# A change to a kernel

A Trainium2 kernel in raw Bass. Each change is traced through the code before it is run; then its result is given, and at the end why.

## The inputs

From the reference program:

~~~python
kernel_name = 'mk_decoder_preln_d2_seqx_r8_3070c4'
~~~

The reference program's inputs, by name, type and shape:

~~~text
x: float32 [4, 256, 256]
ctx_1024: float32 [4, 256, 128]
fside_BxSx2_0: float32 [4, 256, 2]
L0_attn_w_qkv: float32 [768, 256]
L0_attn_b_qkv: float32 [768]
L0_attn_w_out: float32 [256, 256]
L0_attn_b_out: float32 [256]
L0_xattn_Wq: float32 [128, 128]
L0_xattn_bq: float32 [128]
L0_xattn_Wk: float32 [128, 128]
L0_xattn_bk: float32 [128]
L0_ffn_weight1: bfloat16 [704, 256]
L0_ffn_weight2: bfloat16 [704, 256]
L0_ffn_weight3: bfloat16 [256, 704]
L1_attn_W_in: float32 [3080, 256]
L1_attn_conv_w: float32 [2560, 4]
L1_attn_conv_b: float32 [2560]
L1_attn_A: float32 [8]
L1_attn_D: float32 [8]
L1_attn_dt_bias: float32 [8]
L1_attn_norm_weight: float32 [512]
L1_attn_W_out: float32 [256, 512]
L1_xattn_Wq: float32 [256, 256]
L1_xattn_Wkv: float32 [128, 512]
L1_xattn_Wout: float32 [256, 256]
L1_xattn_bout: float32 [256]
L1_ffn_ln1_w: float32 [256]
L1_ffn_ln2_w: float32 [256]
L1_ffn_Wq: float32 [256, 4096]
L1_ffn_Wk: float32 [256, 512]
L1_ffn_Wv: float32 [256, 512]
L1_ffn_Wo: float32 [4096, 256]
L1_ffn_Wr: float32 [256, 32]
L1_ffn_expert_bias: float32 [32]
L1_ffn_Wg: float32 [32, 256, 128]
L1_ffn_Wu: float32 [32, 256, 128]
L1_ffn_Wd: float32 [32, 128, 256]
L1_ffn_Wsg: float32 [256, 128]
L1_ffn_Wsu: float32 [256, 128]
L1_ffn_Wsd: float32 [128, 256]
~~~

## The kernel

This version passes the check below. Parts that the changes do not touch are left out, as marked.

~~~python
from contextlib import ExitStack
import concourse.bass as bass
from concourse import mybir
F32 = mybir.dt.float32
BF16 = mybir.dt.bfloat16
F32R = mybir.dt.float32r
ALU = mybir.AluOpType
ACT = mybir.ActivationFunctionType
AX = mybir.AxisListType
P = 128
B = 4
S = 256
D = 256
T = B * S
NT = T // P
KD = D // P
# ... lines 17 to 29 left out
        self.ident = self.sb("ident", [P, P])
        self.ones_row = self.sb("ones_row", [1, P])
        self.minus_half = self.sb("minus_half", [P, 64])
        self.ps = ctx.enter_context(nc.psum_tensor("ps", [P, 8, BANK], F32))
    def sb(self, name, shape, dt=F32, ctx=None):
        return (ctx or self.ctx).enter_context(self.nc.sbuf_tensor(name, shape, dt))
# ... lines 36 to 42 left out
class Norm:
    def __init__(self, core, name, ctx, src, banks, rms=False, out=None, outT=None, weight=None):
        self.core, self.src, self.banks, self.rms, self.weight = core, src, banks, rms, weight
# ... lines 46 to 87 left out
    def tensor(self, e):
        for pair in range(NT // 2):
            e.wait_ge(self.s_n, 2 * pair + 2)
            if pair >= 2:
                e.wait_ge(self.s_T, pair - 1)
            bank = self.core.ps[:, self.banks[pair % 2], :].rearrange("p (k t) -> p k t", k=KD)
# ... lines 94 to 98 left out
    def scalar(self, e):
        for pair in range(NT // 2):
            e.wait_ge(self.s_turned, pair + 1)
            bank = self.core.ps[:, self.banks[pair % 2], :].rearrange("p (k t) -> p k t", k=KD)
            if self.weight is None:
                e.activation(self.outT[:, :, pair * S:(pair + 1) * S], bank, ACT.Copy).then_inc(self.s_T, 1)
            else:
                for k in range(KD):
                    ins = e.activation(self.outT[:, k, pair * S:(pair + 1) * S], bank[:, k, :], ACT.Copy,
                                       scale=self.weight[:, k:k + 1])
                ins.then_inc(self.s_T, 1)
    def wait_T(self, e, pairs=NT // 2):
        e.wait_ge(self.s_T, pairs)
def small_head_attention(core, tag, nh, w, io, rope):
    nc, ps = core.nc, core.ps
# ... lines 114 to 127 left out
    S_BANK, T_BANK, AV_BANK, G_BANK, RING_BANK = 0, 2, 4, 5, 6
# ... lines 129 to 132 left out
    for at in range(FIRST, LAST):
# ... lines 134 to 149 left out
    with ExitStack() as ctx:
        sb = lambda n, s, dt=F32: core.sb(tag + n, s, dt, ctx)
# ... lines 152 to 164 left out
        rest = sb("rest", [P, 2, 2 * D])
# ... lines 166 to 177 left out
        s_round = sem("ring_filled")
        s_raw = [sem("raw_q"), sem("raw_k")]
        s_hi = [sem("high_q"), sem("high_k")]
        s_rest = [sem("rest_q"), sem("rest_k")]
# ... lines 182 to 190 left out
        if rope:
# ... lines 192 to 196 left out
            part = sb("part", [P, 2, 2, 2 * D])
# ... lines 198 to 207 left out
        heads = lambda a: a.rearrange("p (a c) -> p a c", c=hd)
        bank = lambda r: ps[:, RING_BANK + r % 2, :]
        def emptied(what):
            kind, i = what[0], what[1]
# ... lines 212 to 246 left out
        def _(e):
            e.tensor_copy(ident16[:], core.ident[:]).then_inc(s_id, 1)
            for b in range(B):
                pair = slice(2 * b, 2 * b + 2)
                e.wait_ge(s_mv, 2 * b + 2)
                e.tensor_scalar(ve[:, pair], mv[:, pair, 1], LN_EPS, None, ALU.add).then_inc(s_ve, 1)
                e.wait_ge(s_ve, b + 1)
                e.tensor_tensor(rstd[:, pair], ve[:, pair], core.minus_half[:, 0:2], ALU.pow).then_inc(s_rstd, 1)
# ... lines 255 to 270 left out
            for b in range(B):
                if rope:
                    for m in range(2):
                        e.wait_ge(s_ro[m], 3 * (b + 1))
                        if b >= 1:
                            e.wait_ge(s_rest[m], b)
                        e.tensor_tensor(raw[:, m, :], part[:, m, 0, :], part[:, m, 1, :], ALU.add).then_inc(s_raw[m], 1)
                for m in range(2):
                    copies(b, m)
                if b == 0:
                    e.wait_ge(s_n, NT)
                    e.wait_ge(s_late, 32)
                    for t in range(NT):
                        ins = e.tensor_tensor(core.x[:, t, :], core.x[:, t, :], bo[:], ALU.add)
                    ins.then_inc(s_bo, 1)
        @block.tensor
        def _(e):
# ... lines 288 to 340 left out
            def turn_maxima(c):
# ... lines 342 to 345 left out
                mm.then_inc(s_round, 1)
            def turn(b, what, ready):
# ... lines 348 to 354 left out
                mm.then_inc(s_round, 1)
            def project(b, what, weights, blocks, of):
# ... lines 357 to 362 left out
                mm.then_inc(s_round, 1)
            def stack(b, m, c):
# ... lines 365 to 374 left out
                mm.then_inc(s_round, 1)
# ... lines 376 to 419 left out
        def _(e):
# ... lines 421 to 427 left out
            def copy_group(u):
# ... lines 429 to 431 left out
                e.activation(attG[:, u % 2, :], ps[:, AV_BANK, 0:S], ACT.Copy).then_inc(s_gc, 1)
            def copy_maxima(c):
                r = rounds["max", c]
                e.wait_ge(s_round, r + 1)
                if c >= 2:
                    e.wait_ge(s_row, 16 * HG * (c - 1))
                e.activation(nmaxT[:, c % 2, :], bank(r).bitcast(BF16)[0:4 * CU, 0:S], ACT.Copy).then_inc(s_mT, 1)
            def copy_turned(b, what, done):
                r = rounds[what, b]
                e.wait_ge(s_round, r + 1)
                e.activation(normT[:, :, b * S:(b + 1) * S], bank(r).rearrange("p (k t) -> p k t", k=KD),
                             ACT.Copy).then_inc(done, 1)
            def high(b, m):
                e.wait_ge(s_raw[m], b + 1)
                if b >= PB:
                    e.wait_ge(s_round, rounds["stack", b - PB, m, 3] + 1)
                e.activation(place(b, m, 0), heads(raw[:, m, :]), ACT.Copy).then_inc(s_hi[m], 1)
            def middle(b, m):
                e.wait_ge(s_rest[m], b + 1)
                e.activation(place(b, m, (3, 1)[m]), heads(rest[:, m, :]), ACT.Copy).then_inc(s_mid[m], 1)
            def copy_stack(b, c):
                r = rounds["stack", b, 0, c]
                e.wait_ge(s_round, r + 1)
                out = bank(r).bitcast(BF16).rearrange("p (g t) -> p g t", g=4)
                e.activation(stacks[0][0:HG * PITCH, 4 * c:4 * c + 4, b * S:(b + 1) * S], out[0:HG * PITCH],
                             ACT.Copy).then_inc(s_stk[0], 1)
# ... lines 458 to 486 left out
        def _(e):
# ... lines 488 to 517 left out
            def take(b, m):
                r = rounds["qk"[m], b]
                e.wait_ge(s_round, r + 1)
# ... lines 521 to 532 left out
                else:
                    bias = (bq, bk)[m][:, None, :].to_broadcast([P, 2, D])
                    both = lambda a: a.rearrange("p (j n) -> p j n", j=2)
# ... lines 536 to 539 left out
                    else:
                        e.wait_ge(s_b, 48)
                        e.tensor_tensor(both(raw[:, 1, :]), both(bank(r)), bias, ALU.add).then_inc(s_raw[1], 1)
            def remainder(b, m):
                e.wait_ge(s_hi[m], b + 1)
                e.tensor_tensor(heads(rest[:, m, :]), heads(raw[:, m, :]), place(b, m, 0),
                                ALU.subtract).then_inc(s_rest[m], 1)
# ... lines 547 to 550 left out
            def take_values(b):
                r = rounds["v", b]
                e.wait_ge(s_round, r + 1)
# ... lines 554 to 556 left out
                of = bank(r).rearrange("p (k h c) -> p k h c", k=2, c=hd)
                if rope:
                    e.tensor_copy(out, of).then_inc(s_vc, 1)
                else:
                    e.wait_ge(s_b, 48)
                    e.tensor_tensor(out, of, bv[:].rearrange("p (h c) -> p h c", c=hd)[:, None, :, :]
                                    .to_broadcast([P, 2, nh, hd]), ALU.add).then_inc(s_vc, 1)
            def copy_stack(b, c):
                r = rounds["stack", b, 1, c]
                e.wait_ge(s_round, r + 1)
# ... lines 567 to 569 left out
            def add(b):
                r = rounds["out", b]
                e.wait_ge(s_round, r + 1)
                e.wait_ge(s_bo, 1)
                e.tensor_tensor(core.x[:, 2 * b:2 * b + 2, :], core.x[:, 2 * b:2 * b + 2, :],
                                bank(r).rearrange("p (j n) -> p j n", j=2), ALU.add).then_inc(s_add, 1)
# ... lines 576 to 582 left out
            if rope:
                e.wait_ge(s_pos, 16)
                arg = turns[:].rearrange("p n t (c i m) -> p n t c i m", c=2, i=2)
                for i in range(2):
                    for m in range(2):
                        f = ROPE_BASE ** (-i / 2)
                        e.tensor_scalar(arg[:, 0, :, :, i, m], pos[:], f, PI / 2, ALU.mult, ALU.add)
                        ins = e.tensor_scalar(arg[:, 1, :, :, i, m], pos[:], (2 * m - 1) * f, None, ALU.mult)
                ins.then_inc(s_rt, 1)
# ... lines 592 to 630 left out
def stage_cross_0(core, d):
    nc, ps = core.nc, core.ps
    with ExitStack() as ctx:
        sb = lambda n, s, dt=F32: core.sb("x0_" + n, s, dt, ctx)
# ... lines 635 to 656 left out
        def _(e):
# ... lines 658 to 672 left out
            def turn(b):
# ... lines 674 to 676 left out
                bank = ps[:, 4 + b % 2, :].rearrange("p (k q) -> p k q", k=2)
# ... lines 678 to 711 left out
        def _(e):
# ... lines 713 to 718 left out
            def normalise(b):
# ... lines 720 to 724 left out
                for j in range(2):
                    ins = e.tensor_scalar(attn[:, b % 2, j * S:(j + 1) * S], prob[:, b % 2, j * S:(j + 1) * S],
                                          rinv[:, b, j:j + 1], None, ALU.mult)
                ins.then_inc(s_an, 1)
# ... lines 729 to 747 left out
FF = 704
FT = (FF + P - 1) // P
NB = 64
NSB = 32
NG = D * FF // (NB * NSB)
# ... lines 753 to 760 left out
class Nf4:
    def __init__(self, core, ctx, dram):
        sb = lambda n, s, dt=BF16: core.sb("nf4_" + n, s, dt, ctx)
        self.core, self.dram = core, dram
# ... lines 765 to 773 left out
        self.rows = sb("rows", [P, KD, 33], F32)
# ... lines 775 to 780 left out
        self.ones = sb("ones", [NG, NG], F32)
# ... lines 782 to 820 left out
    def gpsimd(self, e):
        e.memset(self.ones[:], 1.0).then_inc(self.s_ones, 1)
        e.tensor_copy(self.ident16[:], self.core.ident[:]).then_inc(self.s_ones, 1)
    def banks(self, m):
        return (4, 4, 3)[m], (4 * NG, 4 * NG, BANK)[m]
    def tensor(self, e, mean_bank):
        ps, ident = self.core.ps, self.core.ident
# ... lines 828 to 881 left out
    def scalar_copies(self, e, m, mean_bank):
        e.wait_ge(self.s_packT, 1 if m < 2 else 2)
        if m < 2:
            of = self.core.ps[0:96, mean_bank, 0:2 * NG].rearrange("p (m g) -> p m g", m=2)
            out = self.turnedU, self.turnedU16
        else:
            of = self.core.ps[0:33, 3, 0:D]
            out = self.turnedD, self.turnedD16
        for tile in out:
            e.activation(tile[:], of, ACT.Copy).then_inc(self.s_copied, 1)
    def scalar_spread(self, e, m):
        n, width = self.banks(m)
        e.wait_ge(self.s_spread, m + 1)
        e.activation(self.spread[m][:], self.core.ps[:, 0:n, 0:width], ACT.Copy).then_inc(self.s_spreadc, 1)
    def vector_scalers(self, e, bank):
        n = 0
        def step(ins):
            nonlocal n
            n += 1
            ins.then_inc(self.s_step, 1)
# ... lines 902 to 949 left out
def stage_ffn_0(core, d):
    nc, ps = core.nc, core.ps
    with ExitStack() as ctx:
        sb = lambda n, s, dt=F32: core.sb("f0_" + n, s, dt, ctx)
# ... lines 954 to 970 left out
        rest = FF - full * P
        size = lambda f: P if f < full else rest
# ... lines 973 to 1014 left out
        def _(e):
            norm.scalar(e)
            norm.wait_T(e)
            e.activation(xH[:], norm.outT[:], ACT.Copy).then_inc(s_xh, 1)
# ... lines 1019 to 1022 left out
            for m in range(2):
                e.wait_ge(nf4.s_w, m + 1)
                e.activation(upT[m][:].rearrange("p k f -> p (k f)"), nf4.back[m][:].rearrange("p c n -> p (c n)"),
                             ACT.Copy).then_inc(s_wc, 1)
            nf4.scalar_spread(e, 2)
            e.wait_ge(nf4.s_w, 3)
            e.activation(downT[:].rearrange("p f n -> p (f n)"), nf4.back[2][:].rearrange("p c n -> p (c n)"),
                         ACT.Copy).then_inc(s_wc, 1)
            for i in range(2 * FT + 1):
# ... lines 1032 to 1037 left out
                if i >= 1:
                    half, f, n = (i - 1) // FT, (i - 1) % FT, size((i - 1) % FT)
                    e.wait_ge(s_h, i)
                    e.activation(hH[0:n, f, half * BANK:(half + 1) * BANK], h[0:n, (i - 1) % 2, :],
                                 ACT.Copy).then_inc(s_hh, 1)
# ... lines 1043 to 1066 left out
NHM = 8
HM = 64
DI = NHM * HM
NST = 128
CONV = DI + 2 * NHM * NST
CT = CONV // P
XT = DI // P
TAPS = 4
def stage_mamba_1(core, d):
    nc, ps = core.nc, core.ps
    ORDER = []
    for c in range(CT):
        ORDER.append(("conv", c))
# ... lines 1080 to 1086 stand in the diff
    with ExitStack() as ctx:
        sb = lambda n, s, dt=F32: core.sb("m1_" + n, s, dt, ctx)
        sem = lambda n: core.sem("m1_" + n)
        stats, mv = sb("ln_stats", [P, NT, 6]), sb("ln_mv", [P, NT, 2])
        ve, rstd = sb("ln_ve", [P, NT]), sb("ln_rstd", [P, NT])
        normed, lnT = sb("normed", [P, 4, D]), sb("ln_T", [P, KD, T])
        win = sb("win", [P, KD, DI + CONV + NHM])
        wo = sb("wo", [P, XT, D])
        conv_w, conv_b = sb("conv_w", [P, CT, TAPS]), sb("conv_b", [P, CT])
        bias_row, a_row = sb("bias_row", [P, NHM]), sb("a_row", [P, NHM])
        d_col, nw = sb("d_col", [P, XT]), sb("nw", [P, XT])
        tri, after, ones = sb("tri", [P, 2 * P]), sb("after", [P, P]), sb("ones", [P, P], F32R)
        afterR = sb("after_r", [P, P], F32R)
        mask16, ident16 = sb("mask16", [P, P], BF16), sb("ident16", [P, P], BF16)
        halves, pick = sb("halves", [P, 32]), sb("pick", [NHM, PAIRS, P])
        raw, dt, mag, log1p = (sb(n, [P, NT * NHM]) for n in ("dt_raw", "dt", "mag", "log1p"))
        a_dt = sb("a_dt", [P, NT, NHM])
        aH, aL = sb("a_high", [P, NT, NHM], F32R), sb("a_low", [P, NT, NHM], F32R)
        rest = sb("rest", [P, B, NHM])
        acc = sb("acc", [P, 2, T])
# ... lines 1107 to 1113 stand in the diff
        growA = room[:, 0:1024].rearrange("p (r j l) -> p r j l", r=2, j=2)
        growB = room[:, 1024:1536].rearrange("p (r j l) -> p r j l", r=2, j=2)
        mixA = room[:, 1536:2560].rearrange("p (r j l) -> p r j l", r=2, j=2)
        mixB = room[:, 2560:3072].rearrange("p (r j l) -> p r j l", r=2, j=2)
        y = room[:, 3072:5120].rearrange("p (r q l) -> p r q l", r=2, q=PAIRS)
        yn = room[:, 5120:6144].rearrange("p (q l) -> p q l", q=PAIRS)
        sq = acc[:].rearrange("p r (q l) -> p r q l", q=PAIRS)
        s_small, s_wx, s_wb, s_wc, s_wz = (sem(n) for n in ("small_in", "w_x_in", "w_b_in", "w_c_in", "w_z_in"))
        s_const, s_late = sem("constants_in"), sem("late_in")
        s_set, s_round = sem("ident16_set"), sem("constants_rounded")
        s_st, s_mv, s_ve, s_rstd, s_n, s_tn, s_T = (sem("ln_" + n) for n in (
            "stats", "moments", "variances", "rstds", "normed", "pair_turned", "pair_T"))
        s_pj, s_t3, s_cv, s_si, s_sz = (sem(n) for n in ("channels", "first_tap", "taps", "channels_silu", "z_silu"))
        s_dt, s_dtv, s_al = sem("dt_product"), sem("dt_step"), sem("a_low")
        s_xt, s_xd = sem("x_turned"), sem("x_scaled")
        s_rest, s_restc = sem("rest_product"), sem("rest_copied")
        s_R, s_seg, s_grow, s_cb, s_mix = (sem(n) for n in ("rows_made", "growths", "exps", "cb", "mix"))
# ... lines 1131 to 1135 left out
        X0, B0, C0, DT0 = DI, 2 * DI, 2 * DI + NHM * P, DI + CONV
        @block.sync
        def _(e):
# ... lines 1139 to 1142 left out
            e.dma_start(win[:, :, X0:B0], d["m1_winT"][:, :, X0:B0]).then_inc(s_wx, 16)
            e.dma_start(win[:, :, DT0:], d["m1_winT"][:, :, DT0:]).then_inc(s_wx, 16)
            e.dma_start(win[:, :, B0:C0], d["m1_winT"][:, :, B0:C0]).then_inc(s_wb, 16)
            e.dma_start(win[:, :, 0:X0], d["m1_winT"][:, :, 0:X0]).then_inc(s_wz, 16)
            e.dma_start(win[:, :, C0:DT0], d["m1_winT"][:, :, C0:DT0]).then_inc(s_wc, 16)
            for src, dst in (("tri", tri), ("after", after), ("mask16_causal", mask16)):
                e.dma_start(dst[:], d[src]).then_inc(s_const, 16)
# ... lines 1150 to 1152 left out
        def _(e):
            for half in range(2):
                a = slice(4 * half, 4 * half + 4)
                e.wait_ge(s_mv, 4 * half + 4)
                e.tensor_scalar(ve[:, a], mv[:, a, 1], LN_EPS, None, ALU.add).then_inc(s_ve, 1)
                e.wait_ge(s_ve, half + 1)
                e.tensor_tensor(rstd[:, a], ve[:, a], core.minus_half[:, a], ALU.pow).then_inc(s_rstd, 1)
            e.tensor_copy(ident16[:], core.ident[:]).then_inc(s_set, 1)
            e.wait_ge(s_dtv, 8)
            e.tensor_tensor(aL[:], a_dt[:], aH[:].bitcast(F32), ALU.subtract).then_inc(s_al, 1)
            e.wait_ge(s_const, 48)
            e.wait_ge(s_al, 1)
# ... lines 1165 to 1179 stand in the diff
        @block.tensor
        def _(e):
            def turn(pair):
# ... lines 1183 to 1189 stand in the diff
                                         core.ident[:])
                mm.then_inc(s_tn, 1)
            def channels(i, half):
# ... lines 1193 to 1215 stand in the diff
                    e.wait_ge(s_T, 2)
                channels(i, 0)
                if i == 0:
                    turn(2)
                    turn(3)
                    e.wait_ge(s_T, 4)
                channels(i, 1).then_inc(s_pj, 1)
                if i == DT_AT:
                    for t in range(NT):
                        for k in range(KD):
# ... lines 1226 to 1242 stand in the diff
                e.matmul(a_of[:, :, 0:P], afterR[:], R[:, r, 0, 0], start=True, stop=False, skip_group_check=True)
                e.matmul(a_of[:, :, 0:P], afterR[:], R[:, r, 1, 0], start=False, stop=False, skip_group_check=True)
                e.matmul(a_of[:, :, 0:P], mask16[:], two(ident16), start=False, stop=True, skip_group_check=True)
                e.matmul(a_of[:, :, P:S], ones[:], R[:, r, 0, 1], start=False, stop=False, skip_group_check=True)
                e.matmul(a_of[:, :, P:S], ones[:], R[:, r, 1, 1], start=False, stop=True, skip_group_check=True)
                e.matmul(b_of, afterR[:], R[:, r, 0, 1], start=True, stop=False, skip_group_check=True)
                e.matmul(b_of, afterR[:], R[:, r, 1, 1], start=False, stop=False, skip_group_check=True)
                e.matmul(b_of, mask16[:], two(ident16), start=False, stop=True, skip_group_check=True).then_inc(s_seg, 1)
            def products(n):
                b, q = n // PAIRS, n % PAIRS
# ... lines 1253 to 1261 left out
            def outputs(n):
                b, q = n // PAIRS, n % PAIRS
# ... lines 1264 to 1266 left out
                place = lambda j, a: ps[HM * j:HM * (j + 1), Y + n % 2, a]
                of = lambda j, t: xdt[:, 2 * b + t, (2 * q + j) * HM:(2 * q + j + 1) * HM]
                for j in range(2):
                    e.matmul(place(j, slice(0, S)), of(j, 0), mixA[:, n % 2, j, :], start=True, stop=False)
                for j in range(2):
                    mm = e.matmul(place(j, slice(P, S)), of(j, 1), mixB[:, n % 2, j, :], start=False, stop=True)
                mm.then_inc(s_y, 1)
            def sums(b):
                e.wait_ge(s_sq, PAIRS * (b + 1))
                if b >= 1:
                    e.wait_ge(s_yn, PAIRS * (b - 1) + 2)
                for q in range(PAIRS):
                    mm = e.matmul(ps[32 * q:32 * q + 32, NORM, 0:S], halves[:], sq[:, b % 2, q, :], start=True, stop=True)
                mm.then_inc(s_sum, 1)
            def turn_sums(b):
                e.wait_ge(s_sumc, b + 1)
                for t in range(2):
                    mm = e.transpose(ps[:, NORM, S + t * P:S + (t + 1) * P], turned[:, t * P:(t + 1) * P], core.ident[:])
                mm.then_inc(s_sumT, 1)
            def turn_rms(b):
                e.wait_ge(s_rs, b + 1)
                for t in range(2):
                    mm = e.transpose(ps[0:NHM, NORM, t * P:(t + 1) * P], rs[:, t, :], core.ident[:])
                mm.then_inc(s_rT, 1)
            def spread(b):
# ... lines 1292 to 1294 left out
                for q in range(PAIRS):
                    mm = e.matmul(ps[:, NORM + q // 2, q % 2 * S:(q % 2 + 1) * S], pick[:, q, :], rsT[:], start=True,
                                  stop=True)
                    if q % 2:
                        mm.then_inc(s_sp, 1)
            def project(b):
                e.wait_ge(s_yn, PAIRS * (b + 1))
                for t in range(2):
                    for q in range(PAIRS):
                        mm = e.matmul(ps[:, OUT, t * D:(t + 1) * D], yn[:, q, t * P:(t + 1) * P], wo[:, q, :],
                                      start=(q == 0), stop=(q == PAIRS - 1))
# ... lines 1306 to 1311 stand in the diff
                    if n == 0:
                        e.wait_ge(s_si, CT)
                    products(n)
                if n == 0:
                    e.wait_ge(s_xd, 2 * XT)
                    e.wait_ge(s_late, 80)
                    e.wait_ge(s_restc, 1)
                if 1 <= n <= N:
                    outputs(n - 1)
                b = n // PAIRS - 1
                if 0 <= b < B:
                    if n % PAIRS == 1:
                        sums(b)
                    if n % PAIRS == 2:
                        turn_sums(b)
                if 0 <= b - 1 < B:
                    if n % PAIRS == 0:
                        turn_rms(b - 1)
                        spread(b - 1)
                    if n % PAIRS == 1:
                        project(b - 1)
        @block.scalar
        def _(e):
            def silu(c):
                e.wait_ge(s_cv, 3 * (c + 1))
                out = xT[:, c, :] if c < XT else bT[:, c - XT, :] if c < XT + NHM else cT[:, c - XT - NHM, :]
# ... lines 1338 to 1349 stand in the diff
                if c >= 2:
                    e.wait_ge(s_si, c - 1)
                e.activation(acc[:, c % 2, :], both, ACT.Identity, bias=conv_b[:, c:c + 1],
                             scale=conv_w[:, c, TAPS - 1:TAPS]).then_inc(s_t3, 1)
                if c >= 1:
                    silu(c - 1)
                if c == 3:
                    e.wait_ge(s_dtv, 1)
                    e.activation(mag[:], raw[:], ACT.Abs).then_inc(s_dtv, 1)
                    e.wait_ge(s_dtv, 2)
                    e.activation(mag[:], mag[:], ACT.Exp, scale=-1.0).then_inc(s_dtv, 1)
                if c == 5:
                    e.wait_ge(s_dtv, 4)
                    e.activation(log1p[:], mag[:], ACT.Ln).then_inc(s_dtv, 1)
# ... lines 1364 to 1375 stand in the diff
                b, q, r = n // PAIRS, n % PAIRS, n % 2
                e.wait_ge(s_seg, n + 1)
                if n >= 2:
                    e.wait_ge(s_mix, 2 * (n - 1))
                e.activation(growA[:, r, :, 0:P], a_of[:, :, 0:P], ACT.Exp)
                for j in range(2):
                    ins = e.activation(growA[:, r, j, P:S], a_of[:, j, P:S], ACT.Exp,
                                       bias=rest[:, b, 2 * q + j:2 * q + j + 1])
                ins.then_inc(s_grow, 1)
                e.activation(growB[:, r], ps[:, SB, 0:S].rearrange("p (j l) -> p j l", j=2), ACT.Exp).then_inc(s_grow, 1)
            def square(n):
                b, q = n // PAIRS, n % PAIRS
# ... lines 1388 to 1391 left out
            def copy_sums(b):
# ... lines 1393 to 1395 left out
                e.activation(turned[:], ps[:, NORM, 0:S], ACT.Copy).then_inc(s_sumc, 1)
            def copy_rms(b):
# ... lines 1398 to 1400 left out
                e.activation(rsT[:], ps[0:NHM, NORM, 0:S], ACT.Copy).then_inc(s_rTc, 1)
            for n in range(N + 8):
                if n < N:
                    exps(n)
                b = n // PAIRS - 1
                if 0 <= b - 1 < B and n % PAIRS == 0:
                    copy_rms(b - 1)
                if 1 <= n <= N:
                    square(n - 1)
                if 0 <= b < B and n % PAIRS == 1:
                    copy_sums(b)
        @block.vector
        def _(e):
# ... lines 1414 to 1417 left out
                        e.wait_ge(s_st, u + 1)
                        e.bn_aggr(mv[:, u, :], stats[:, u, :]).then_inc(s_mv, 1)
            for t in range(NT):
                if t % 4 == 0:
                    e.wait_ge(s_rstd, t // 4 + 1)
                if t >= 4 and t % 2 == 0:
                    e.wait_ge(s_tn, t // 2 - 1)
                e.tensor_scalar(normed[:, t % 4, :], core.x[:, t, :], mv[:, t, 0:1], rstd[:, t:t + 1],
# ... lines 1426 to 1444 stand in the diff
                    else:
                        e.wait_ge(s_cv, 3 * c + back - 1)
                    e.scalar_tensor_tensor(sums[:, :, back:S], chan[:, :, 0:S - back],
                                           conv_w[:, c, TAPS - 1 - back:TAPS - back], sums[:, :, back:S],
                                           ALU.mult, ALU.add).then_inc(s_cv, 1)
                if c == 2:
                    e.wait_ge(s_dt, 1)
                    e.tensor_tensor(raw[:].rearrange("p (t h) -> p t h", h=NHM),
                                    ps[:, 7, 0:NT * NHM].rearrange("p (t h) -> p t h", h=NHM),
                                    bias_row[:, None, :].to_broadcast([P, NT, NHM]), ALU.add).then_inc(s_dtv, 1)
                if c == 4:
                    e.wait_ge(s_dtv, 3)
                    e.tensor_scalar(mag[:], mag[:], 1.0, None, ALU.add).then_inc(s_dtv, 1)
                if c == 6:
                    e.wait_ge(s_dtv, 5)
                    e.scalar_tensor_tensor(dt[:], raw[:], 0.0, log1p[:], ALU.max, ALU.add).then_inc(s_dtv, 1)
# ... lines 1461 to 1467 stand in the diff
                r = n % 2
                e.wait_ge(s_cb, n + 1)
                if n >= 2:
                    e.wait_ge(s_y, n - 1)
                e.wait_ge(s_grow, 2 * n + 1)
                e.tensor_tensor(mixA[:, r].rearrange("p j l -> p (j l)"), growA[:, r].rearrange("p j l -> p (j l)"),
                                ps[:, CA, :], ALU.mult).then_inc(s_mix, 1)
# ... lines 1475 to 1477 left out
            def gate(n):
                b, q = n // PAIRS, n % PAIRS
                a = slice(b * S, (b + 1) * S)
                e.wait_ge(s_y, n + 1)
                if b >= 2:
                    e.wait_ge(s_yn, PAIRS * (b - 2) + q + 1)
                    e.wait_ge(s_sq, n - 2 * PAIRS + 1)
                out = y[:, b % 2, q, :]
                e.scalar_tensor_tensor(out, xT[:, q, a], d_col[:, q:q + 1], ps[:, Y + n % 2, 0:S],
# ... lines 1487 to 1489 left out
            def variances(b):
# ... lines 1491 to 1493 left out
                of = ps[:, NORM, S:2 * S].rearrange("p (t q c) -> p t q c", t=2, q=PAIRS)[:, :, :, 0:2]
                e.tensor_scalar(var[:].rearrange("p t (q j) -> p t q j", j=2), of, 1.0 / HM, LN_EPS,
                                ALU.mult, ALU.add).then_inc(s_var, 1)
            def normalise(b):
                for q in range(PAIRS):
# ... lines 1499 to 1509 left out
            for n in range(N + 8):
                if n < N:
                    mix(n)
                if 1 <= n <= N:
                    gate(n - 1)
                b = n // PAIRS - 1
                if 0 <= b < B and n % PAIRS == 2:
                    variances(b)
                if 0 <= b - 1 < B:
                    if n % PAIRS == 0:
                        normalise(b - 1)
                    if n % PAIRS == 2:
                        residual(b - 1)
NQ = 32
# ... lines 1524 to 1526 left out
def stage_attention_1(core, d):
    nc, ps, res = core.nc, core.ps, core.res
    NP = NQ // 2
    N = NP * B
# ... lines 1531 to 1536 left out
    for n in range(N):
# ... lines 1538 to 1546 left out
    with ExitStack() as ctx:
        sb = lambda n, s, dt=F32: core.sb("a1_" + n, s, dt, ctx)
# ... lines 1549 to 1565 left out
        ones = sb("ones", [P, 32])
# ... lines 1567 to 1596 left out
        seq = lambda b: slice(b * S, (b + 1) * S)
        two = lambda a: a[:, None, :].to_broadcast([P, 2, P])
# ... lines 1599 to 1622 left out
        def target(i):
            what = pieces[i]
            if what[0] == "k":
                _, g, half = what
                a = slice(half * BANK, (half + 1) * BANK)
# ... lines 1628 to 1652 left out
        def _(e):
            e.tensor_copy(ident16[:], core.ident[:]).then_inc(s_set, 1)
            e.memset(ones16[:], 1.0).then_inc(s_set, 1)
            e.memset(ones[:], 1.0).then_inc(s_set, 1)
# ... lines 1657 to 1691 left out
        def _(e):
            def three(out, pairs, first=True, last=True):
                terms = [(aH, bH, aL, bL) for aH, aL, bH, bL in pairs]
                n = 3 * len(terms)
                at = 0
# ... lines 1697 to 1701 left out
            def turn(b):
# ... lines 1703 to 1705 left out
                bank = ps[:, b % 2, :].rearrange("p (k t) -> p k t", k=KD)
# ... lines 1707 to 1763 left out
            def scores(n):
# ... lines 1765 to 1774 left out
                both = [w[:, p % 2, :, a:a + S] for w in (qH, qL)]
# ... lines 1776 to 1782 left out
                both = [w[:, p % 2, :, a + P:a + S] for w in (qH, qL)]
# ... lines 1784 to 1786 left out
            def sums(m):
                e.wait_ge(s_ex, 4 * m + 4)
                e.wait_ge(s_max, min(2 * m + 3, N))
# ... lines 1790 to 1820 left out
            def project(s):
# ... lines 1822 to 1826 left out
                for t in range(2):
                    at = lambda j: slice(j * S + t * P, j * S + (t + 1) * P)
# ... lines 1829 to 1868 left out
        def _(e):
            def const_high(n):
                w, wH, s = ((wk, wkH, s_wk), (wv, wvH, s_wv))[n]
                e.wait_ge(s, 16)
                e.activation(wH[:], w[:], ACT.Copy).then_inc(s_wch, 1)
            def wq_high(p):
                e.wait_ge(s_wq[p % 2], 16 * (p // 2 + 1))
                e.activation(wqH[:, p % 2], wq[:, p % 2], ACT.Copy).then_inc(s_wqh, 1)
            def wo_high(p):
                e.wait_ge(s_wo[p % 2], 16 * (p // 2 + 1))
                e.activation(woH[:, p % 2], wo[:, p % 2], ACT.Copy).then_inc(s_woh, 1)
            def h_high(b):
                e.wait_ge(s_tn, b + 1)
                bank = ps[:, b % 2, :].rearrange("p (k t) -> p k t", k=KD)
                for k in range(KD):
                    ins = e.activation(hH[:, k, seq(b)], bank[:, k, :], ACT.Copy, scale=ln1[:, k:k + 1])
                ins.then_inc(s_hh, 1)
            def v_copy(t):
                e.wait_ge(s_v, t + 1)
                e.activation(v[:, t, :], ps[:, (P2_LONG, AV, SPREAD, OUT)[t % 4], :], ACT.Copy).then_inc(s_vc, 1)
            def high(i):
# ... lines 1890 to 1893 left out
                e.activation(high_part, raw[:, i % 2, :], ACT.Copy).then_inc(s_xh, 1)
            def shifts(n):
# ... lines 1896 to 1898 left out
                for j in range(2):
                    for t in range(2):
                        ins = e.activation(shift[:, n % 2, 2 * j + t, :], core.ident[:], ACT.Copy,
                                           scale=nmax[:, n % 2, j, t:t + 1])
                ins.then_inc(s_D, 1)
# ... lines 1904 to 1910 left out
            def inverse_high(m):
                e.wait_ge(s_inv, m + 1)
                e.activation(invH[:, m % 2, :], inv[:, m % 2, :], ACT.Copy).then_inc(s_ih, 1)
            def copy_spread(s):
# ... lines 1915 to 1917 left out
                e.activation(over[:, s % 2, :], ps[:, SPREAD, :], ACT.Copy).then_inc(s_over, 1)
            def o_high(s):
# ... lines 1920 to 1922 left out
                e.activation(oH[:, s % OR, :], o[:, s % 2, :], ACT.Copy).then_inc(s_oh, 1)
# ... lines 1924 to 1931 left out
            e.activation(pick[:], pick32[:], ACT.Copy).then_inc(s_pickr, 1)
# ... lines 1933 to 1965 left out
        def _(e):
# ... lines 1967 to 1983 left out
            def h_low(b):
                e.wait_ge(s_hh, b + 1)
                bank = ps[:, b % 2, :].rearrange("p (k t) -> p k t", k=KD)
                for k in range(KD):
                    ins = e.scalar_tensor_tensor(hL[:, k, seq(b)], bank[:, k, :], ln1[:, k:k + 1],
                                                 hH[:, k, seq(b)].bitcast(F32), ALU.mult, ALU.subtract)
                ins.then_inc(s_hl, 1)
# ... lines 1991 to 2065 left out
NE = 32
TOPK = 8
SLOTS = 4
def stage_moe_1(core, d):
    nc, ps, res = core.nc, core.ps, core.res
    with ExitStack() as ctx:
        sb = lambda n, s, dt=F32: core.sb("e1_" + n, s, dt, ctx)
# ... lines 2073 to 2077 left out
        score, key, rest = sb("score", [P, NT, NE]), sb("key", [P, NT, NE]), sb("rest", [P, NT, NE])
# ... lines 2079 to 2093 left out
        s_g, s_u, s_si = sem("gate_product"), sem("up_product"), sem("gate_silu")
# ... lines 2095 to 2124 left out
        def _(e):
# ... lines 2126 to 2134 left out
            def weigh(i, s, half):
# ... lines 2136 to 2138 left out
                e.wait_ge(s_si, i * (2 * SLOTS) + (done + 1))
# ... lines 2140 to 2151 left out
        def _(e):
# ... lines 2153 to 2166 left out
            def up(i, s):
                slot = s % SLOTS
                e.wait_ge(s_wl, i * SLOTS + (s + 1))
                for half in range(2):
                    h = slice(half * BANK, (half + 1) * BANK)
                    done = 2 * s + half
                    if s > 0:
                        e.wait_ge(s_si, i * (2 * SLOTS) + (done - 1))
# ... lines 2175 to 2205 left out
        def _(e):
# ... lines 2207 to 2211 left out
            def silu(i, s, half):
# ... lines 2213 to 2215 left out
                e.activation(gate[:, half, :], ps[:, 2 * half, :], ACT.Silu).then_inc(s_si, 1)
            def weights_high(i, s):
                e.wait_ge(s_we[s % SLOTS], i * 16 + (16 + 16 * (s // SLOTS)))
                e.activation(weH[:, s % SLOTS, :], we[:, s % SLOTS, :], ACT.Copy).then_inc(s_wh, 1)
            def act_high(i, s, half):
                e.wait_ge(s_act, i * (2 * SLOTS) + (2 * s + half + 1 + 1))
                e.activation(actH[:, s % 2, half * BANK:(half + 1) * BANK], act[:, half, :],
                             ACT.Copy).then_inc(s_ah, 1)
# ... lines 2224 to 2236 left out
        def _(e):
# ... lines 2238 to 2243 left out
            def step(ins):
                nonlocal n
                n += 1
                ins.then_inc(s_st, 1)
# ... lines 2248 to 2297 left out
def load_stage(core, dram):
    x = dram["x"].rearrange("(t p) d -> p t d", p=P)
    with ExitStack() as ctx:
# ... lines 2301 to 2304 left out
        def _(e):
            e.dma_start(core.x[:], x).then_inc(s_in, 16)
            e.dma_start(core.ident[:], dram["ident"]).then_inc(s_in, 16)
# ... lines 2308 to 2334 left out
        core = Core(nc, ctx)
# ... lines 2336 to 2338 left out
def constants(np, bf16):
# ... lines 2340 to 2342 left out
    ones = np.ones((P, P), np.float32)
# ... lines 2344 to 2346 left out
    half = P // 2
# ... lines 2348 to 2355 left out
    pair = np.arange(NHM // 2)[None, :, None]
# ... lines 2357 to 2362 left out
    of = np.full(FT * P, -9)
# ... lines 2364 to 2369 left out
def kernel(**inputs):
# ... lines 2371 to 2376 left out
    heads = lambda m: m.reshape(KD, P, NQ, P).transpose(2, 1, 0, 3)
# ... lines 2378 to 2422 left out
~~~

## The check

Each version is built for the chip and then run in the instruction-level simulator with its race detector on. The run must end, and the outputs must be finite and agree with the reference within bounds. A version can fail by a data race, a semaphore race, a deadlock, NaN or inf, wrong values, a read of memory that it has not written, or a refusal by the build. The simulator fills memory that was never written with NaN and refuses most reads of bytes that still belong to an earlier tile.

## Change 1, to the kernel above

~~~diff
--- before.py
+++ after.py
@@ -1080,7 +1080,7 @@
         if c in (4, 8, 12, 16):
             ORDER.append(("z", c // 4 - 1))
     AT = {what: i for i, what in enumerate(ORDER)}
-    DT_AT, TURN_AT = 1, 8
+    DT_AT, TURN_AT, RING, RR = 1, 8, 3, 3
     PAIRS = NHM // 2
     N = B * PAIRS
     SA, SB, CA, CB, Y, NORM, OUT = 0, 1, 2, 3, 4, 6, 7
@@ -1107,7 +1107,7 @@
         xT, szT = sb("xT", [P, XT, T]), sb("szT", [P, XT, T])
         bT, cT = sb("bT", [P, NHM, T]), sb("cT", [P, NHM, T])
         xdt = sb("xdt", [P, NT, DI])
-        R = sb("rows", [P, 2, 2, 2, 2, P], F32R)
+        R = sb("rows", [P, RR, 2, 2, 2, P], F32R)
         var, rs = sb("var", [P, 2, NHM]), sb("rms", [P, 2, NHM])
         turned, rsT = sb("sums", [P, S]), sb("rmsT", [NHM, S])
         room = win[:].rearrange("p k n -> p (k n)")
@@ -1165,15 +1165,15 @@
             for n in range(N + 4):
                 b, q = n // PAIRS, n % PAIRS
                 if n < N:
-                    if n >= 2:
-                        e.wait_ge(s_seg, n - 1)
+                    if n >= RR:
+                        e.wait_ge(s_seg, n - RR + 1)
                     for part, a in enumerate((aH, aL)):
                         of = a[:, 2 * b:2 * b + 2, 2 * q:2 * q + 2, None].bitcast(F32)
-                        ins = e.tensor_tensor(R[:, n % 2, part], tri[:, None, None, 0:P].to_broadcast([P, 2, 2, P]),
+                        ins = e.tensor_tensor(R[:, n % RR, part], tri[:, None, None, 0:P].to_broadcast([P, 2, 2, P]),
                                               of.to_broadcast([P, 2, 2, P]), ALU.mult)
                     ins.then_inc(s_R, 1)
-                if n >= 6 and n % PAIRS == 2:
-                    b = (n - 6) // PAIRS
+                if n >= 8 and n % PAIRS == 0 or n == N + 3:
+                    b = (n - 8) // PAIRS if n < N + 3 else B - 1
                     e.wait_ge(s_var, b + 1)
                     e.tensor_tensor(rs[:].rearrange("p t h -> p (t h)"), var[:].rearrange("p t h -> p (t h)"),
                                     core.minus_half[:, 0:2 * NHM], ALU.pow).then_inc(s_rs, 1)
@@ -1183,7 +1183,7 @@
                 e.wait_ge(s_n, 2 * pair + 2)
                 if pair >= 2:
                     e.wait_ge(s_T, pair - 1)
-                bank = ps[:, 5 + pair % 2, :].rearrange("p (k t) -> p k t", k=KD)
+                bank = ps[:, 6 + pair % 2, :].rearrange("p (k t) -> p k t", k=KD)
                 for j in range(2):
                     for k in range(KD):
                         mm = e.transpose(bank[:, k, j * P:(j + 1) * P], normed[:, 2 * (pair % 2) + j, k * P:(k + 1) * P],
@@ -1193,23 +1193,22 @@
                 kind, c = ORDER[i]
                 at = (c if kind == "z" else XT + c) * P
                 for k in range(KD):
-                    mm = e.matmul(ps[:, 2 * (i % 2) + half, :], win[:, k, at:at + P],
+                    mm = e.matmul(ps[:, 2 * (i % RING) + half, :], win[:, k, at:at + P],
                                   lnT[:, k, half * BANK:(half + 1) * BANK], start=(k == 0), stop=(k == KD - 1))
                 return mm
-            def turn_x(c):
-                e.wait_ge(s_si, c + 1)
-                for half in range(2):
-                    if c >= 1:
-                        e.wait_ge(s_xd, 2 * (c - 1) + half + 1)
-                    for t in range(4):
-                        at = (4 * half + t) * P
-                        mm = e.transpose(ps[:, 5 + half, t * P:(t + 1) * P], xT[:, c, at:at + P], core.ident[:])
-                    mm.then_inc(s_xt, 1)
+            def turn_x(m):
+                e.wait_ge(s_si, m // 2 + 1)
+                if m >= 1:
+                    e.wait_ge(s_xd, m)
+                for t in range(4):
+                    at = (m % 2 * 4 + t) * P
+                    mm = e.transpose(ps[:, 6, t * P:(t + 1) * P], xT[:, m // 2, at:at + P], core.ident[:])
+                mm.then_inc(s_xt, 1)
             turn(0)
             turn(1)
             for i, (kind, c) in enumerate(ORDER):
-                if i >= 2:
-                    was, of = ORDER[i - 2]
+                if i >= RING:
+                    was, of = ORDER[i - RING]
                     e.wait_ge(*((s_cv, 3 * (of + 1)) if was == "conv" else (s_sz, of + 1)))
                 e.wait_ge(*((s_wz, 16) if kind == "z" else (s_wx, 32) if c < XT else (s_wb, 16) if c < XT + NHM else (s_wc, 16)))
                 if i == 0:
@@ -1226,17 +1225,18 @@
                             mm = e.matmul(ps[:, 7, t * NHM:(t + 1) * NHM], lnT[:, k, t * P:(t + 1) * P], win[:, k, DT0:],
                                           start=(k == 0), stop=(k == KD - 1))
                     mm.then_inc(s_dt, 1)
-                if kind == "conv" and TURN_AT <= c < TURN_AT + XT:
+                if kind == "conv" and TURN_AT <= c < TURN_AT + 2 * XT:
                     turn_x(c - TURN_AT)
-            e.wait_ge(s_dtv, 7)
-            e.wait_ge(s_const, 48)
-            e.matmul(ps[:, 7, 64:96], after[:], a_dt[:].rearrange("p (b t) h -> p t b h", t=2)[:, 0], start=True, stop=True)\
-                .then_inc(s_rest, 1)
+                if kind == "conv" and c == 9:
+                    e.wait_ge(s_dtv, 7)
+                    e.wait_ge(s_const, 48)
+                    e.matmul(ps[:, 7, 64:96], after[:], a_dt[:].rearrange("p (b t) h -> p t b h", t=2)[:, 0],
+                             start=True, stop=True).then_inc(s_rest, 1)
             two = lambda a: a[:, None, :].to_broadcast([P, 2, P])
             a_of = ps[:, SA, :].rearrange("p (j l) -> p j l", j=2)
             b_of = ps[:, SB, 0:S].rearrange("p (j l) -> p j l", j=2)
             def growths(n):
-                r = n % 2
+                r = n % RR
                 e.wait_ge(s_R, n + 1)
                 if n >= 1:
                     e.wait_ge(s_grow, 2 * n)
@@ -1306,6 +1306,7 @@
                 mm.then_inc(s_o, 1)
             e.wait_ge(s_round, 2)
             e.wait_ge(s_set, 1)
+            e.wait_ge(s_cv, 3 * (CT - 2))
             for n in range(N + 8):
                 if n < N:
                     growths(n)
@@ -1338,12 +1339,12 @@
                 e.activation(out, acc[:, c % 2, :], ACT.Silu).then_inc(s_si, 1)
             for pair in range(NT // 2):
                 e.wait_ge(s_tn, pair + 1)
-                e.activation(lnT[:, :, pair * S:(pair + 1) * S], ps[:, 5 + pair % 2, :].rearrange("p (k t) -> p k t", k=KD),
+                e.activation(lnT[:, :, pair * S:(pair + 1) * S], ps[:, 6 + pair % 2, :].rearrange("p (k t) -> p k t", k=KD),
                              ACT.Copy).then_inc(s_T, 1)
             e.wait_ge(s_small, 64)
             for i, (kind, c) in enumerate(ORDER):
                 e.wait_ge(s_pj, i + 1)
-                both = ps[:, 2 * (i % 2):2 * (i % 2) + 2, :].rearrange("p a n -> p (a n)")
+                both = ps[:, 2 * (i % RING):2 * (i % RING) + 2, :].rearrange("p a n -> p (a n)")
                 if kind == "z":
                     e.activation(szT[:, c, :], both, ACT.Silu).then_inc(s_sz, 1)
                     continue
@@ -1364,12 +1365,14 @@
                 if c == 7:
                     e.wait_ge(s_dtv, 7)
                     e.activation(aH[:], a_dt[:], ACT.Copy).then_inc(s_dtv, 1)
+                if c == 9:
+                    e.wait_ge(s_const, 48)
+                    e.activation(afterR[:], after[:], ACT.Copy).then_inc(s_round, 1)
+                    e.activation(ones[:], tri[:, P:2 * P], ACT.Copy).then_inc(s_round, 1)
+                if c == 11:
+                    e.wait_ge(s_rest, 1)
+                    e.activation(rest[:].rearrange("p b h -> p (b h)"), ps[:, 7, 64:96], ACT.Copy).then_inc(s_restc, 1)
             silu(CT - 1)
-            e.wait_ge(s_const, 48)
-            e.activation(afterR[:], after[:], ACT.Copy).then_inc(s_round, 1)
-            e.activation(ones[:], tri[:, P:2 * P], ACT.Copy).then_inc(s_round, 1)
-            e.wait_ge(s_rest, 1)
-            e.activation(rest[:].rearrange("p b h -> p (b h)"), ps[:, 7, 64:96], ACT.Copy).then_inc(s_restc, 1)
             e.wait_ge(s_restc, 1)
             a_of = ps[:, SA, :].rearrange("p (j l) -> p j l", j=2)
             def exps(n):
@@ -1426,19 +1429,18 @@
                                 ALU.subtract, ALU.mult).then_inc(s_n, 1)
             e.wait_ge(s_small, 64)
             seqs = lambda a: a.rearrange("p (b t) -> p b t", b=B)
-            def scale_x(c):
-                for half in range(2):
-                    e.wait_ge(s_xt, 2 * c + half + 1)
-                    t = slice(4 * half, 4 * half + 4)
-                    of = dt[:].rearrange("p (t h) -> p t h", h=NHM)[:, t, 2 * c:2 * c + 2, None]
-                    heads = lambda a: a.rearrange("p t (j n) -> p t j n", j=2)
-                    e.tensor_tensor(heads(xdt[:, t, c * P:(c + 1) * P]),
-                                    heads(ps[:, 5 + half, :].rearrange("p (t n) -> p t n", t=4)),
-                                    of.to_broadcast([P, 4, 2, HM]), ALU.mult).then_inc(s_xd, 1)
+            def scale_x(m):
+                e.wait_ge(s_xt, m + 1)
+                c, t = m // 2, slice(m % 2 * 4, m % 2 * 4 + 4)
+                of = dt[:].rearrange("p (t h) -> p t h", h=NHM)[:, t, 2 * c:2 * c + 2, None]
+                heads = lambda a: a.rearrange("p t (j n) -> p t j n", j=2)
+                e.tensor_tensor(heads(xdt[:, t, c * P:(c + 1) * P]),
+                                heads(ps[:, 6, :].rearrange("p (t n) -> p t n", t=4)),
+                                of.to_broadcast([P, 4, 2, HM]), ALU.mult).then_inc(s_xd, 1)
             for c in range(CT):
                 i = AT["conv", c]
                 sums = seqs(acc[:, c % 2, :])
-                chan = seqs(ps[:, 2 * (i % 2):2 * (i % 2) + 2, :].rearrange("p a n -> p (a n)"))
+                chan = seqs(ps[:, 2 * (i % RING):2 * (i % RING) + 2, :].rearrange("p a n -> p (a n)"))
                 for back in range(1, TAPS):
                     if back == 1:
                         e.wait_ge(s_t3, c + 1)
@@ -1461,7 +1463,7 @@
                     e.wait_ge(s_dtv, 6)
                     e.tensor_tensor(a_dt[:], dt[:].rearrange("p (t h) -> p t h", h=NHM),
                                     a_row[:, None, :].to_broadcast([P, NT, NHM]), ALU.mult).then_inc(s_dtv, 1)
-                if TURN_AT <= c < TURN_AT + XT:
+                if TURN_AT <= c < TURN_AT + 2 * XT:
                     scale_x(c - TURN_AT)
             e.wait_ge(s_late, 80)
             def mix(n):
~~~

### Trace

1. Hunks in order.
- Constants: `RING, RR = 3, 3` join `DT_AT, TURN_AT = 1, 8`.
- `R` goes from 2 to 3 slots on its first free dimension.
- GpSimd: slot `n % RR`, a wait on `s_seg` of `n - RR + 1`, and new trips for `rs`.
- `turn`: PSUM banks 5/6 become 6/7.
- `channels`: banks `2 * (i % RING) + half`, so 0 to 5. `turn_x(m)` turns half a channel tile into bank 6. The ring wait looks back 3.
- The `rest` product in bank 7 moves to conv 9, and `growths` uses `r = n % RR`.
- A new PE wait `s_cv, 3 * (CT - 2)`.
- Scalar: bank 6/7 in `lnT`, ring banks in `both`, `afterR`/`ones` at c == 9, `rest` at c == 11.
- Vector: `scale_x(m)` on bank 6, ring banks in `chan`, and 8 calls of it.

2. Schedule by hand. CT = 2560/128 = 20 and XT = 4. ORDER has 24 entries: conv0-4 at 0-4, z0 at 5, conv5-8 at 6-9, z1 at 10, conv9-12 at 11-14, z2 at 15, conv13-16 at 16-19, z3 at 20, conv17-19 at 21-23.

3. Is a ring bank rewritten before its readers finish? At i = 3 the banks are 0,1, and the wait is on ORDER[0] = conv0, `s_cv` >= 3. Scalar's read of that bank gave `s_t3`, which the vector waits on before its first tap, so both readers are covered. At i = 8 (conv7) the look-back is 5 = z0 with `s_sz` >= 1. At i = 23 (conv19, banks 4,5) it is 20 = z3 with `s_sz` >= 4. The three users of the index (PE, scalar, vector) all apply `% RING` to the ORDER position. The ring is sound.

4. Do banks 6 and 7 clash between the norm transposes and later users? Pair 2 in bank 6 waits for `s_T` >= 1 and pair 3 in bank 7 for `s_T` >= 2. The `dt` product in bank 7, columns 0:64, comes at i = 1, after PE has passed `e.wait_ge(s_T, 4)`, so scalar's reads of both banks are over. The vector reads `dt` at c == 2. The next write to bank 7 is the `rest` product, which first waits `s_dtv` >= 7. Value 7 is the `a_dt` write in the vector's c == 6 block, later than that read, so there is no collision and the bits cleared by its start=True touch nothing still being accumulated. Closed.

5. Does the single bank 6 survive eight turns? PE at conv c = 8+m waits `s_si` >= m//2+1 and, for m >= 1, `s_xd` >= m. `scale_x(m-1)` gives `s_xd` = m after reading the bank. First: m = 0 takes xT[:,0], t = 0..3. Middle: m = 3 takes tile 1, columns 512 to 1023, and `scale_x` uses t slice 4:8 with c = 1, which agrees. Last: m = 7 at conv15, tile 3. The count reaches 8, and `e.wait_ge(s_xd, 2 * XT)` asks for 8. The four transposes fill 512 fp32 columns, one bank. `dt` was written at c == 6 and the vector waited `s_dtv` >= 6 there.

6. Can these waits make a cycle? PE conv 8+m needs `scale_x(m-1)`, done by the vector at c = 7+m, whose channels PE issued earlier. The vector at c = 8+m needs `s_xt` = m+1, which PE gives at conv 8+m with only older needs. Scalar at conv c needs taps of c-1, behind `scale_x` of c-2, behind PE's conv c-2. Each edge points back.

7. The moved `rest` product. PE at conv 9 (i = 11) waits `s_dtv` >= 7: the vector at c == 6 needs scalar's c == 5 step (value 5), which needs value 4 from c == 4. All concern earlier convs. `s_const` >= 48 comes from the sync queue; lines 1139 to 1142 and 1150 to 1152 are left out, though the printed loads around it carry no wait. Scalar at c == 11 waits `s_rest` >= 1, already issued by PE at conv 9. No cycle. The bank 7 copy ends with `s_restc`, and PE waits `s_restc` >= 1 at n = 0, before `spread` or `project` write bank 7.

8. What ordering did the moved `s_round` carry? Formerly those increments followed `silu(CT - 1)`, so they told PE that ring reads were over. Now they come at c == 9. `growths(0)` writes banks 0 and 1, last used by i = 21 = conv17. `e.wait_ge(s_cv, 3 * (CT - 2))` asks 54, exactly the end of conv17's taps, with scalar's read before it. Conv18 sits in 2,3 and conv19 in 4,5; `products(0)` writes 2,3 after `s_si` >= 20, and `silu(19)` waits `s_cv` 60. `outputs` in 4,5 follow. All closed.

9. Does growA, which aliases `win`, start early? `exps(0)` waits `s_seg` >= 1, the increment on the last growth matmul. The Trainium skill's TensorE page says matmuls complete in program order, so every channel product has read `win` by then.

10. `R` ring. At n = 3 GpSimd waits `s_seg` >= 1, the end of growth 0, the last reader of slot 0. At n = 15 it waits 13, growth 12, slot 0. Writer and reader both use `n % RR`; `mask16` and `ident16` are covered by PE's `s_const` and `s_set` waits, `afterR` and `ones` by `s_round` >= 2.

11. `rs` trips. `and` binds before `or`: n = 8, 12, 16 give b = 0, 1, 2, and n = 19 = N+3 gives b = 3; each b once. At n = 8, R(8) is issued first, then `s_var` >= 1 from vector trip 6, which needs growths only up to 6. PE's `turn_rms(0)` at its n = 8 follows growths(8), which has R(8). For b = 3, vector trip 18 precedes PE's n = 20. Overwriting `rs`: rs(1) follows `s_var` 2, from vector trip 10, behind PE's `turn_sums(1)` at n = 10, itself after `turn_rms(0)` at n = 8. The first wait lines of `variances` are left out, but it reads what `turn_sums` makes. Ordered.

12. Space. The printed m1 tiles come to about 186,352 bytes with `R` at 12,288; printed core tiles with x add roughly 9.5 KiB. Against about 208 KiB, some 17 KB remain for core items not shown, such as `res`. Growth is 4,096 bytes, and the total cannot be fully formed.

13. Operands: the new forms keep the engine, dtype and memory of the old ones; GpSimd still touches SBUF only, and `scale_x` has one PSUM input.

14. Weighing: no fault found. The riskiest new access is `growths(0)` into banks 0 and 1 while conv18 and conv19 are still being read; `e.wait_ge(s_cv, 3 * (CT - 2))` closes it. The remaining doubt is in space and unseen wait lines. The forecast is a pass.

Verdict before the run: it passes the check (chance of passing: 88 in 100).

### Result

The version passed the check.

## Why change 1 passed

A near version failed with a data race:

~~~text
PsumBankConflict: PSUM bank conflict (core 0): Activation READ(ps) and the earlier PE WRITE(ps) both use PSUM bank 0, partitions 0-31, and nothing orders them: the earlier instruction is PE instruction #1492 and engine Activation is only synchronized with PE instructions through #1481.
Prior Instruction I-3524 :  PE Matmult out=[dt.float32@ps_set:[[4096, 128], [256, 2], [1, 128]]] in=[dt.bfloat16@m1_ident16_set:[[128, 128], [0, 2], [1, 128]], dt.bfloat16@m1_mask16_set:[[128, 128], [1, 128]]] start_tensor_calc=False stop_tensor_calc=True tile_size=(128, 128) tile_position=(0, 0) 
[cut]
~~~

From that version to this one:

~~~diff
--- before.py
+++ after.py
@@ -1307,4 +1307,5 @@
             e.wait_ge(s_round, 2)
             e.wait_ge(s_set, 1)
+            e.wait_ge(s_cv, 3 * (CT - 2))
             for n in range(N + 8):
                 if n < N:
~~~

After change 1, `growths(0)` writes bank 0 (`SA`) while the channel loop has barely ended. The last channel group in banks 0 and 1 is conv17, at ORDER position 21. The ring waits at positions 22 and 23 look back only to conv16 and z3, so neither covers it. In the kernel before the change, the `afterR` and `ones` copies followed `silu(CT - 1)`, so `e.wait_ge(s_round, 2)` held PE until the taps were done. The change moves those copies to `c == 9`, and the added `e.wait_ge(s_cv, 3 * (CT - 2))` restores the order: 54 increments mean that the vector has finished all three taps of conv17. Its first tap waited for `s_t3`, so scalar's read is over too.

The near version lacks just that line. Its message names the `mask16` by `ident16` matmul, the third of a growth, against an Activation read of bank 0. The read is likely scalar's conv17 access: from conv17's last product, four matmuls of conv18, four of conv19 and three of the growth make 11, and 1481 + 11 = 1492.

The deciding rule comes from the message and the PSUM page: two engines on one bank and quadrant must be ordered.

The trace in hindsight. The forecast was right. Step 8 decided it: it asked what order the moved `s_round` had carried, placed conv17 at position 21 in banks 0 and 1, and closed the access with `3 * (CT - 2)` = 54. The near version's message confirms that risk. Step 14 is loose: the reads at risk in banks 0 and 1 are those of conv17, as step 8 has it; conv18 and conv19 sit in banks 2 to 5, and the added wait does not wait for them. Step 12 is slightly off: "roughly 9.5 KiB" for the printed core tiles is 9,472 bytes, 9.25 KiB; its 186,352 bytes recount correctly. Steps 7, 11 and 12 leaned partly on left-out lines (constant loads, the first waits of `variances`, other core tiles). The pass settles these for the simulator and the build; no chip run is shown.

To carry over. When semaphore increments move earlier in an engine's stream, list every order that the old position gave their waiters, and check that another wait covers each PSUM bank the waiter then writes. With a deeper bank ring, find the last user of each bank that no look-back wait reaches.
